# SBUF placement of the L1 weight table buffer among the kernel's early-phase, set-up and main-loop tensors

A Trainium2 kernel in raw Bass, reviewed for correctness before it was run.

## The reference

~~~python
import numpy as np
import jax
import jax.numpy as jnp
def _softmax(x, axis=-1):
    return jax.nn.softmax(x, axis=axis)
def _gelu(x):
    return jax.nn.gelu(x, approximate=True)
def _silu(x):
    return jax.nn.silu(x)
def _sigmoid(x):
    return jax.nn.sigmoid(x)
def _layernorm(x, axis=-1, eps=1e-05):
    m = jnp.mean(x, axis=axis, keepdims=True)
    v = jnp.var(x, axis=axis, keepdims=True)
    return (x - m) / jnp.sqrt(v + eps)
def _scatter_add(tgt, idx, src, axis=0):
    return tgt.at[idx].add(src)
def _segment_sum(src, seg, n):
    return jax.ops.segment_sum(src, seg, n)
kernel_name = 'mk_cond_resid_d4_seqx_r4_10edf6'
def setup_inputs(seed: int=0):
    np.random.seed(seed)
    _w = jnp.asarray
    def _rec_inputs():
        import jax
        import jax.numpy as jnp
        _rk = jax.random.key(seed)
        x = -0.003407 + 1.001 * jax.random.normal(jax.random.fold_in(_rk, 1), (32, 64, 512), jnp.float32)
        _lenS = 64 - jax.random.randint(jax.random.fold_in(_rk, 7), (32,), 0, max(1, 64 // 4) + 1, jnp.int32)
        _lenS2 = 64 - jax.random.randint(jax.random.fold_in(_rk, 8), (32,), 0, max(1, 64 // 4) + 1, jnp.int32)
        itok_Bx257_0_4111 = jax.random.randint(jax.random.fold_in(_rk, 11), (32, 257), 0, 1028, jnp.int32)
        itok_B_37_3939 = jax.random.randint(jax.random.fold_in(_rk, 12), (32,), 37, 985, jnp.int32)
        itok_B_0_7 = jax.random.randint(jax.random.fold_in(_rk, 13), (32,), 0, 8, jnp.int32)
        itok_B_0_3 = jax.random.randint(jax.random.fold_in(_rk, 14), (32,), 0, 4, jnp.int32)
        itok_B_0_6 = jax.random.randint(jax.random.fold_in(_rk, 15), (32,), 0, 7, jnp.int32)
        return (x, itok_Bx257_0_4111, itok_B_37_3939, itok_B_0_7, itok_B_0_3, itok_B_0_6)
    x, itok_Bx257_0_4111, itok_B_37_3939, itok_B_0_7, itok_B_0_3, itok_B_0_6 = _rec_inputs()
    def _L0_cond_setup():
        import jax, jax.numpy as jnp
        import numpy as np
        H, G, HD = (8, 4, 64)
        GSZ = H // G
        BLOCK = 16
        WINDOW = 256
        SCALE = 256.0 ** (-0.5)
        EPS = 1e-06
        THETA = 10000.0
        B, T, D = (16, 4, 512)
        NBLK = 257
        def _rms(x, scale):
            var = jnp.mean(x * x, axis=-1, keepdims=True)
            return x * jax.lax.rsqrt(var + EPS) * (1.0 + scale)
        def _rope(x, pos):
            half = HD // 2
            inv = 1.0 / THETA ** (jnp.arange(half, dtype=jnp.float32) / half)
            ang = pos[:, :, None].astype(jnp.float32) * inv
            cos = jnp.cos(ang)[:, None, :, :]
            sin = jnp.sin(ang)[:, None, :, :]
            x1, x2 = (x[..., :half], x[..., half:])
            return jnp.concatenate([x1 * cos - x2 * sin, x2 * cos + x1 * sin], axis=-1)
        key = jax.random.key(seed)
        ks = jax.random.split(key, 10)
        inv_d = 1.0 / np.sqrt(D)
        return {'x': jax.random.normal(ks[0], (B, T, D), jnp.float32), 'Wq': jax.random.normal(ks[1], (H * HD, D), jnp.float32) * inv_d, 'Wk': jax.random.normal(ks[2], (G * HD, D), jnp.float32) * inv_d, 'Wv': jax.random.normal(ks[3], (G * HD, D), jnp.float32) * inv_d, 'Wo': jax.random.normal(ks[4], (D, H * HD), jnp.float32) * inv_d, 'q_norm_scale': jax.random.normal(ks[5], (HD,), jnp.float32) * 0.02, 'k_norm_scale': jax.random.normal(ks[6], (HD,), jnp.float32) * 0.02, 'k_blocks': jax.random.normal(ks[7], (B * NBLK, G, BLOCK, HD), jnp.float32), 'v_blocks': jax.random.normal(ks[8], (B * NBLK, G, BLOCK, HD), jnp.float32), 'block_tables': jnp.arange(B * NBLK, dtype=jnp.int32).reshape(B, NBLK), 'kv_lens': jax.random.randint(ks[9], (B,), 0, 1024, dtype=jnp.int32)}
    _L0_cond_all = _L0_cond_setup()
    _L0_cond_in = {k: v for k, v in _L0_cond_all.items() if k in ('Wq', 'Wk', 'Wv', 'Wo', 'q_norm_scale', 'k_norm_scale', 'k_blocks', 'v_blocks')}
    del _L0_cond_all
    def _L1_cond_setup():
        import jax, jax.numpy as jnp
        import numpy as np
        B, C, D, T, N_SUBJECTS = (128, 64, 64, 512, 8)
        key = jax.random.key(seed)
        kx, ks, kw = jax.random.split(key, 3)
        x = jax.random.normal(kx, (B, C, T), dtype=jnp.float32)
        subjects = jax.random.randint(ks, (B,), 0, N_SUBJECTS, dtype=jnp.int64)
        weights = jax.random.normal(kw, (N_SUBJECTS, C, D), dtype=jnp.float32) * (1.0 / C ** 0.5)
        return {'x': x, 'subjects': subjects, 'weights': weights}
    _L1_cond_all = _L1_cond_setup()
    _L1_cond_in = {k: v for k, v in _L1_cond_all.items() if k in ('weights',)}
    del _L1_cond_all
    def _L2_cond_setup():
        import jax, jax.numpy as jnp
        import numpy as np
        B, S, D_IN, D_OUT, R, E = (8, 512, 512, 512, 16, 4)
        key = jax.random.key(seed)
        ks = jax.random.split(key, 7)
        x = jax.random.normal(ks[0], (B, S, D_IN), dtype=jnp.float32)
        W_base = jax.random.normal(ks[1], (D_OUT, D_IN), dtype=jnp.float32) * 0.02
        Wt = jax.random.normal(ks[2], (D_IN, D_IN), dtype=jnp.float32) * 0.02
        A = jax.random.normal(ks[3], (E, R, D_IN), dtype=jnp.float32) * 0.02
        B_w = jax.random.normal(ks[4], (E, D_OUT, R), dtype=jnp.float32) * 0.02
        Wp = jax.random.normal(ks[5], (D_OUT, D_OUT), dtype=jnp.float32) * 0.02
        scaling = jnp.ones((E,), dtype=jnp.float32)
        adapter_idx = jax.random.randint(ks[6], (B,), 0, E)
        return {'x': x, 'W_base': W_base, 'Wt': Wt, 'A': A, 'B_w': B_w, 'Wp': Wp, 'scaling': scaling, 'adapter_idx': adapter_idx}
    _L2_cond_all = _L2_cond_setup()
    _L2_cond_in = {k: v for k, v in _L2_cond_all.items() if k in ('W_base', 'Wt', 'A', 'B_w', 'Wp', 'scaling')}
    del _L2_cond_all
    def _L3_cond_setup():
        import jax, jax.numpy as jnp
        import numpy as np
        B, T, D_IN, D_OUT = (16, 512, 512, 512)
        N_ADAPTERS, RANK = (8, 16)
        key = jax.random.key(seed)
        k_x, k_w, k_a, k_b, k_s, k_idx = jax.random.split(key, 6)
        x = jax.random.normal(k_x, (B, T, D_IN), dtype=jnp.float32)
        W = jax.random.normal(k_w, (D_OUT, D_IN), dtype=jnp.float32) * (1.0 / np.sqrt(D_IN))
        A = jax.random.normal(k_a, (N_ADAPTERS, RANK, D_IN), dtype=jnp.float32) * 0.02
        Bm = jax.random.normal(k_b, (N_ADAPTERS, D_OUT, RANK), dtype=jnp.float32) * 0.02
        scalings = jnp.ones((N_ADAPTERS,), dtype=jnp.float32)
        adapter_idx = jax.random.randint(k_idx, (B,), 0, N_ADAPTERS, dtype=jnp.int32)
        return {'x': x, 'W': W, 'A': A, 'Bm': Bm, 'scalings': scalings, 'adapter_idx': adapter_idx}
    _L3_cond_all = _L3_cond_setup()
    _L3_cond_in = {k: v for k, v in _L3_cond_all.items() if k in ('W', 'A', 'Bm', 'scalings')}
    del _L3_cond_all
    return {'x': x, 'itok_Bx257_0_4111': itok_Bx257_0_4111, 'itok_B_37_3939': itok_B_37_3939, 'itok_B_0_7': itok_B_0_7, 'itok_B_0_3': itok_B_0_3, 'itok_B_0_6': itok_B_0_6, 'L0_cond_Wq': _L0_cond_in['Wq'], 'L0_cond_Wk': _L0_cond_in['Wk'], 'L0_cond_Wv': _L0_cond_in['Wv'], 'L0_cond_Wo': _L0_cond_in['Wo'], 'L0_cond_q_norm_scale': _L0_cond_in['q_norm_scale'], 'L0_cond_k_norm_scale': _L0_cond_in['k_norm_scale'], 'L0_cond_k_blocks': _L0_cond_in['k_blocks'], 'L0_cond_v_blocks': _L0_cond_in['v_blocks'], 'L1_cond_weights': _L1_cond_in['weights'], 'L2_cond_W_base': _L2_cond_in['W_base'], 'L2_cond_Wt': _L2_cond_in['Wt'], 'L2_cond_A': _L2_cond_in['A'], 'L2_cond_B_w': _L2_cond_in['B_w'], 'L2_cond_Wp': _L2_cond_in['Wp'], 'L2_cond_scaling': _L2_cond_in['scaling'], 'L3_cond_W': _L3_cond_in['W'], 'L3_cond_A': _L3_cond_in['A'], 'L3_cond_Bm': _L3_cond_in['Bm'], 'L3_cond_scalings': _L3_cond_in['scalings']}
def reference(x, itok_Bx257_0_4111, itok_B_37_3939, itok_B_0_7, itok_B_0_3, itok_B_0_6, L0_cond_Wq, L0_cond_Wk, L0_cond_Wv, L0_cond_Wo, L0_cond_q_norm_scale, L0_cond_k_norm_scale, L0_cond_k_blocks, L0_cond_v_blocks, L1_cond_weights, L2_cond_W_base, L2_cond_Wt, L2_cond_A, L2_cond_B_w, L2_cond_Wp, L2_cond_scaling, L3_cond_W, L3_cond_A, L3_cond_Bm, L3_cond_scalings):
    import jax
    import jax.numpy as jnp
    def _L0_cond_ref(x, Wq, Wk, Wv, Wo, q_norm_scale, k_norm_scale, k_blocks, v_blocks, block_tables, kv_lens):
        import jax, jax.numpy as jnp
        import numpy as np
        H, G, HD = (8, 4, 64)
        GSZ = H // G
        BLOCK = 16
        WINDOW = 256
        SCALE = 256.0 ** (-0.5)
        EPS = 1e-06
        THETA = 10000.0
        B, T, D = (16, 4, 512)
        NBLK = 257
        def _rms(x, scale):
            var = jnp.mean(x * x, axis=-1, keepdims=True)
            return x * jax.lax.rsqrt(var + EPS) * (1.0 + scale)
        def _rope(x, pos):
            half = HD // 2
            inv = 1.0 / THETA ** (jnp.arange(half, dtype=jnp.float32) / half)
            ang = pos[:, :, None].astype(jnp.float32) * inv
            cos = jnp.cos(ang)[:, None, :, :]
            sin = jnp.sin(ang)[:, None, :, :]
            x1, x2 = (x[..., :half], x[..., half:])
            return jnp.concatenate([x1 * cos - x2 * sin, x2 * cos + x1 * sin], axis=-1)
        Bx, Tx, _ = x.shape
        q = jnp.einsum('btd,od->bto', x, Wq).reshape(Bx, Tx, H, HD).transpose(0, 2, 1, 3)
        k = jnp.einsum('btd,od->bto', x, Wk).reshape(Bx, Tx, G, HD).transpose(0, 2, 1, 3)
        v = jnp.einsum('btd,od->bto', x, Wv).reshape(Bx, Tx, G, HD).transpose(0, 2, 1, 3)
        q = _rms(q, q_norm_scale)
        k = _rms(k, k_norm_scale)
        pos = kv_lens[:, None] + jnp.arange(Tx, dtype=jnp.int32)
        q = _rope(q, pos)
        k = _rope(k, pos)
        slot = pos // BLOCK
        off = pos % BLOCK
        blk = jnp.take_along_axis(block_tables, slot, axis=1)
        k_blocks = k_blocks.at[blk, :, off, :].set(k.transpose(0, 2, 1, 3))
        v_blocks = v_blocks.at[blk, :, off, :].set(v.transpose(0, 2, 1, 3))
        k_all = k_blocks[block_tables].transpose(0, 2, 1, 3, 4).reshape(Bx, G, -1, HD)
        v_all = v_blocks[block_tables].transpose(0, 2, 1, 3, 4).reshape(Bx, G, -1, HD)
        S = k_all.shape[2]
        qg = q.reshape(Bx, G, GSZ, Tx, HD)
        scores = jnp.einsum('bghtd,bgsd->bghts', qg, k_all) * SCALE
        kpos = jnp.arange(S, dtype=jnp.int32)
        allowed = (kpos[None, None, :] <= pos[:, :, None]) & (kpos[None, None, :] > pos[:, :, None] - WINDOW)
        scores = jnp.where(allowed[:, None, None, :, :], scores, -jnp.inf)
        p = jax.nn.softmax(scores, axis=-1)
        o = jnp.einsum('bghts,bgsd->bghtd', p, v_all).reshape(Bx, H, Tx, HD)
        o = o.transpose(0, 2, 1, 3).reshape(Bx, Tx, H * HD)
        return jnp.einsum('bto,do->btd', o, Wo)
    def _L1_cond_ref(x, subjects, weights):
        import jax, jax.numpy as jnp
        import numpy as np
        B, C, D, T, N_SUBJECTS = (128, 64, 64, 512, 8)
        w = weights[subjects]
        out = jnp.einsum('bct,bcd->bdt', x, w)
        return out
    def _L2_cond_ref(x, W_base, Wt, A, B_w, Wp, scaling, adapter_idx):
        import jax, jax.numpy as jnp
        import numpy as np
        B, S, D_IN, D_OUT, R, E = (8, 512, 512, 512, 16, 4)
        base = jnp.einsum('bsi,oi->bso', x, W_base)
        h = jnp.einsum('bsi,ji->bsj', x, Wt)
        Ab = A[adapter_idx]
        Bb = B_w[adapter_idx]
        sc = scaling[adapter_idx]
        z = jnp.einsum('bsj,brj->bsr', h, Ab)
        l = jnp.einsum('bsr,bor->bso', z, Bb)
        lora_out = jnp.einsum('bso,po->bsp', l, Wp) * sc[:, None, None]
        return base + lora_out
    def _L3_cond_ref(x, W, A, Bm, scalings, adapter_idx):
        import jax, jax.numpy as jnp
        import numpy as np
        B, T, D_IN, D_OUT = (16, 512, 512, 512)
        N_ADAPTERS, RANK = (8, 16)
        H = jnp.einsum('btd,od->bto', x, W)
        A_b = A[adapter_idx]
        B_b = Bm[adapter_idx]
        s_b = scalings[adapter_idx]
        xa = jnp.einsum('btd,brd->btr', x, A_b)
        delta = jnp.einsum('btr,bor->bto', xa, B_b)
        delta = jax.lax.stop_gradient(delta * s_b[:, None, None])
        return H + delta
    x = x + _L0_cond_ref(x, L0_cond_Wq, L0_cond_Wk, L0_cond_Wv, L0_cond_Wo, L0_cond_q_norm_scale, L0_cond_k_norm_scale, L0_cond_k_blocks, L0_cond_v_blocks, itok_Bx257_0_4111, itok_B_37_3939)
    x = x + _L1_cond_ref(x, itok_B_0_7, L1_cond_weights)
    x = x + _L2_cond_ref(x, L2_cond_W_base, L2_cond_Wt, L2_cond_A, L2_cond_B_w, L2_cond_Wp, L2_cond_scaling, itok_B_0_3)
    x = x + _L3_cond_ref(x, L3_cond_W, L3_cond_A, L3_cond_Bm, L3_cond_scalings, itok_B_0_6)
    return x
_drawn_inputs = setup_inputs
def setup_inputs(seed=0):
    import zlib
    import numpy as np
    out = dict(_drawn_inputs(seed))
    spreads = {'L2_cond_scaling': (1.0, 0.6), 'L3_cond_scalings': (1.0, 0.6)}
    factors = {'L0_cond_Wk': 9.153,
     'L0_cond_q_norm_scale': 57.143,
     'L0_cond_k_norm_scale': 64.0,
     'L2_cond_Wt': 8.0,
     'L2_cond_A': 8.0,
     'L2_cond_B_w': 8.0,
     'L2_cond_Wp': 8.0,
     'L2_cond_W_base': 5.239}
    for name, (base, spread) in spreads.items():
        noise = np.random.default_rng([zlib.crc32(name.encode()), seed]).standard_normal(out[name].shape)
        drawn = base * np.exp(spread * noise) if base else spread * noise
        out[name] = jnp.asarray(drawn.astype(out[name].dtype))
    for name, factor in factors.items():
        out[name] = (out[name] * factor).astype(out[name].dtype)
    return out
~~~

## The kernel before

This version read memory that it had not written, or went out of bounds:

~~~text
RuntimeError: Attempt to read data for sbuf tensor w1_s (id: 100) accessed memory that's potentially conflicting with
  - none (line 151, 
~~~

Parts that the change does not touch are left out, as marked.

~~~python
import concourse.bass as bass
from concourse import mybir
from contextlib import ExitStack
import numpy as np
NB, NT, D = 32, 64, 512
G, HD = 4, 64
BLOCK, WINDOW, NSLOT = 16, 256, 257
NPOOL = 16 * NSLOT
TILES = NB // 2
C = D // 128
WS = 21
NW = 5
WK = WS * BLOCK
CH = 3
KP = WK // CH
SP_ = KP // BLOCK
NE2, NE3, RANK = 4, 8, 16
STAGES = 3
NONE = 4096
NEG = 1.0e30
_WIDTHS = [[("ident", 128), ("diff", WK), ("inv", 32), ("tpos", 1), ("wpos", 1), ("hot3", NE3), ("same_u", 128),
            ("win", 1), ("toff", NW * BLOCK), ("code", 1)],
           [("order", NW * NW * NB), ("off", 1),
            ("spread", SP_ * KP), ("ones", NB)]]
CONST, NCONST = {}, [0, 0]
for _k in range(2):
    for _n, _w in _WIDTHS[_k]:
        CONST[_n] = (_k, NCONST[_k], _w)
        NCONST[_k] += _w
def constants():
    t = [np.zeros((rows, n), np.float32) for rows, n in zip((128, NB), NCONST)]
    def put(name, a):
        k, c, w = CONST[name]
        t[k][:a.shape[0], c:c + w] = a.reshape(a.shape[0], w)
    p = np.arange(128)
    put("ident", np.eye(128))
    put("diff", np.arange(WK)[None, :] - (p % NT)[:, None])
    inv = np.float32(1.0) / (np.float32(10000.0) ** (np.arange(32, dtype=np.float32) / np.float32(32)))
    put("inv", np.broadcast_to(inv.astype(np.float32), (128, 32)))
    put("tpos", (p % NT)[:, None])
    put("wpos", (WINDOW - p % NT)[:, None])
    put("hot3", (p // RANK)[:, None] == np.arange(NE3)[None, :])
    put("same_u", (p // 32 % 2)[:, None] == (p // 64)[None, :])
    put("win", (NSLOT * np.arange(NB))[:, None])
    b = np.arange(NB)
    j = np.arange(NW)
    put("order", (NW * (b[:, None, None, None] - b[None, None, None, :]) + j[None, :, None, None] - j[None, None, :, None] > 0))
    put("toff", np.broadcast_to(np.arange(NW * BLOCK), (NB, NW * BLOCK)))
    put("code", (NT * b + 1)[:, None])
    put("off", np.arange(BLOCK)[:, None])
    q = np.arange(KP)
    put("spread", (q[None, None, :] == BLOCK * np.arange(SP_)[None, :, None] + np.arange(BLOCK)[:, None, None]))
    put("ones", np.ones((NB, NB)))
    return t
class Tile:
    def __init__(self, j, c):
        self.j, self.c = j, c
    def n(self, per, plus):
        return self.j * (2 * per) + (per * self.c + plus)
    def part(self, u):
        return 2 * self.c + u
    def b(self, u, per, plus):
        return self.j * (4 * per) + (per * self.part(u) + plus)
    def ring(self, u):
        q, r = divmod(self.part(u), 4)
        return r, self.j * 48 + 48 * (q + 1)
def after(eng, sem, value):
    if not isinstance(value, int) or value > 0:
        eng.wait_ge(sem, value)
def build(nc, xt, xtok, kvrows, wkv, wq, wo, qs, ks, w1, wb, wt, a2t, b2t, wpt, s2, w3, a3t, b3t, s3,
          table, kvl, picks, const, constf, out):
    f32, i32, f16, f32r = mybir.dt.float32, mybir.dt.int32, mybir.dt.float16, mybir.dt.float32r
    ALU, ACT, AX = mybir.AluOpType, mybir.ActivationFunctionType, mybir.AxisListType.X
    ctx = ExitStack()
    with ctx:
        def sb(name, shape, dt=f32):
            return ctx.enter_context(nc.sbuf_tensor(name, shape, dt))
        def sem(name):
            return ctx.enter_context(nc.semaphore(name))
        newkv = nc.dram_tensor("newkv", [NB * NT, 2 * G * HD], f32).ap()
        newkv_t = newkv.rearrange("(n p) f -> n p f", p=128)
        cst = [sb("cst", [128, NCONST[0]]), sb("cst_few", [NB, NCONST[1]])]
        def con(name, rows=128):
            k, c, w = CONST[name]
            return cst[k][0:rows, c:c + w]
        ident = con("ident")
        w1_tab = nc.dram_tensor("w1_tab", [8, 64, 64], f32).ap()
        down2_tab = nc.dram_tensor("down2_tab", [NE2, 128, C, RANK], f32).ap()
        down3_tab = nc.dram_tensor("down3_tab", [NE3, 128, C, RANK], f32).ap()
        up2_tab = nc.dram_tensor("up2_tab", [NE3 * NE2 * RANK, 512], f32).ap()
        up3_tab = nc.dram_tensor("up3_tab", [NE3 * RANK, 512], f32).ap()
        wide = sb("wide", [128, 2, C, 512])
        wt_s, wpt_s = wide[:, 0], wide[:, 1]
        flat = wide[:].rearrange("p a c n -> p (a c n)")
        prob = [flat[:, G * WK * i:G * WK * (i + 1)].rearrange("p (g k) -> p g k", g=G) for i in range(2)]
        neg_s = flat[:, 2 * G * WK:3 * G * WK].rearrange("p (g k) -> p g k", g=G)
        windows = sb("windows", [128, 4 * CH * 512])
        kv_s = [windows[0:KP, CH * 512 * i:CH * 512 * (i + 1)].rearrange("p (c n) -> p c n", c=CH) for i in range(4)]
        same = windows[0:NB, 0:NW * WS * NB // 2].bitcast(f16).rearrange("p (j n) -> p j n", j=NW)
        rows = windows[0:BLOCK, NW * WS * NB:(NW + 2) * WS * NB].rearrange("p (k n) -> p k n", k=2)
        scl2, scl3 = sb("scl2", [128, 1]), sb("scl3", [128, 1])
        picks_s = sb("picks_s", [1, 3 * NB], i32)
        kvb = sb("kvb", [128, NB], i32)
        kvi = sb("kvi", [128, NB], i32)
        k0f, r0f = sb("k0f", [128, NB]), sb("r0f", [128, NB])
        band = sb("band", [128, NB])
        limit = sb("limit", [128, NB])
        start = sb("start", [128, NB])
        pos = sb("pos", [128, TILES])
        nscale = {"q": sb("qscale", [128, 64]), "k": sb("kscale", [128, 64])}
        costab = {"q": sb("qcos", [128, TILES, 64])}
        sintab = {"q": sb("qsin", [128, TILES, 64])}
        kvc = sb("kvc", [NB, 2], i32)
        kvcf = sb("kvcf", [NB, 3])
        first_slot = sb("first_slot", [NB, 1], i32)
        blk_i = sb("blk_i", [NB, WS], i32)
        blk = sb("blk", [NB, WS])
        cover = sb("cover", [NB, NW * BLOCK], f16)
        code = sb("code", [NB, NW * BLOCK])
        wcode = sb("wcode", [NB, NW * BLOCK], f16)
        idx_all = sb("idx_all", [KP, NB, 2 * CH], i32)
        idx_b = [sb(f"idx_b{i}", [KP, 2 * CH], i32) for i in range(4)]
        xt_s = [sb("xt_s0", [128, C, 128])]
        nr = {}
        for w, h in (("q", 8), ("k", 4)):
            nr[w] = dict(sq=[sb(f"{w}_sq{i}", [128, h, 64]) for i in range(2 if w == "k" else 1)], ss=sb(w + "_ss", [128, h]), ms=sb(w + "_ms", [128, h]),
                         rstd=sb(w + "_rstd", [128, h]), t1=sb(w + "_t1", [128, h, 64]),
                         t2=sb(w + "_t2", [128, h, 64]))
        half = sb("half", [128, 8])
        qrot = sb("qrot", [128, 512])
        negmax = sb("negmax", [128, G])
        psum_p = [sb(f"psum_p{i}", [128, G]) for i in range(2)]
        rinv = [sb(f"rinv{i}", [128, G]) for i in range(2)]
        w1i = [sb(f"w1i{i}", [128, 128]) for i in range(2)]
        m23_s = [sb(f"m23_{w}", [128, C, 512], f32r) for w in ("hi", "lo")]
        wq_s = [sb(f"wq_{w}", [128, C, 512], f32r) for w in ("hi", "lo")]
        xq_s = [sb(f"xq_{w}", [128, C, 128], f32r) for w in ("hi", "lo")]
        wo_s = [sb(f"wo_{w}", [128, C, 512], f32r) for w in ("hi", "lo")]
        qt_s = sb("qt_s", [128, 512])
        early_ctx = ctx.enter_context(ExitStack())
        def early(name, shape, dt=f32):
            return early_ctx.enter_context(nc.sbuf_tensor(name, shape, dt))
        wkv_s = early("wkv_s", [128, C, 512])
        kvo = [early(f"kvo{i}", [128, 512]) for i in range(4)]
        costab["k"], sintab["k"] = early("kcos", [128, TILES, 64]), early("ksin", [128, TILES, 64])
        xq_first = early("xq_first", [128, C, 128])
        xt_s += [early(f"xt_s{i}", [128, C, 128]) for i in range(1, 4)]
        stage = [early(f"stage{i}", [128, 512]) for i in range(STAGES)]
        setup_ctx = ctx.enter_context(ExitStack())
        def setup(name, shape, dt=f32):
            return setup_ctx.enter_context(nc.sbuf_tensor(name, shape, dt))
        ang = setup("ang", [128, TILES, 32])
        turns = setup("turns", [128, TILES, 32])
        rest = setup("rest", [128, TILES, 32])
        sinx = setup("sinx", [128, TILES, 32])
        nsinx = setup("nsinx", [128, TILES, 32])
        cosx = setup("cosx", [128, TILES, 32])
        blkd = setup("blkd", [NB, WS, NB])
        blkrow = setup("blkrow", [NB, WS, NB])
        later = setup("later", [NB, NW, NW * NB], f16)
        wt_tok = setup("wt_tok", [NB, NW * BLOCK])
        wt_ge = setup("wt_ge", [NB, NW * BLOCK])
        none = setup("none", [BLOCK, WS * NB])
        setup_ctx.close()
        wb_s = early("wb_s", [128, C, 512])
        w3_s = early("w3_s", [128, C, 512])
        b3_s = early("b3_s", [128, 512])
        a3_s = early("a3_s", [128, C, 128])
        w1_s = early("w1_s", [64, 8, 64])
        down2_s = early("down2_s", [128, NE2, C, RANK])
        down3_s = early("down3_s", [128, NE3, C, RANK])
        up2t_s = early("up2t_s", [128, C, 2, 64])
        up2_s = early("up2_s", [128, 512])
        cross = early("cross", [128, 64])
        cross_s = early("cross_s", [128, NE3, 64])
        a2_s = early("a2_s", [128, C, 64])
        b2_s = early("b2_s", [128, C, 64])
        early_ctx.close()
        up_s = [sb(f"up_s{i}", [128, 512]) for i in range(NE3 // 2)]
        xtok_s = sb("xtok_s", [128, 512])
        down_sel = [sb(f"down_sel{i}", [128, C, 64]) for i in range(2)]
        up_sel = [sb(f"up_sel{i}", [64, 512]) for i in range(2)]
        kt_s = [sb(f"kt_s{p}", [128, WK]) for p in range(2)]
        mask = [sb(f"mask{i}", [128, WK]) for i in range(2)]
        pt_s = [sb(f"pt_s{i}", [KP, CH, 128]) for i in range(G)]
        x1 = sb("x1", [128, 512])
        x2t = sb("x2t", [128, C, 128])
        x2s = [sb(f"x2_{w}", [128, C, 128], f32r) for w in ("hi", "lo")]
        ot_s = [sb(f"ot_{w}", [128, 4, 128], f32r) for w in ("hi", "lo")]
        zm = sb("zm", [64, 128])
        xo = sb("xo", [128, 512])
        gb = [ctx.enter_context(nc.psum_tensor(f"gb{i}", [128, 512], f32)) for i in range(2)]
        sbk = [ctx.enter_context(nc.psum_tensor(f"sbk{i}", [128, 512], f32)) for i in range(2)]
        tb = [ctx.enter_context(nc.psum_tensor(f"tb{i}", [128, 512], f32)) for i in range(2)]
        ob = [ctx.enter_context(nc.psum_tensor(f"ob{i}", [128, 512], f32)) for i in range(2)]
        names = """l_const l_few l_table l_kvc l_kv l_scale l_wt l_wpt l_wb l_w3 l_w1 l_scl l_picks
            set_dve blk_ready zeroed tab_ready sin_done slot_ready scale_ready qtab_ready
            blkd_ready blkrow_mm blkrow_ev covered same_ready rows0_ready later_ready lose_mm wcode_ready win_mm rows_ready
            idx_mm idx_ready down2_mm down2_ev down3_mm down3_ev up2t_mm up2t_ev up2_mm up2_ev cross_mm cross_ev cross_ready
            wb_ident w3_ident w1_ident m23_mm m23_hi m23_lo b3_scaled up_mm up_ev up_stored tabs_stored split_hi split_lo
            ka_mm k_sq k_copied k_ss k_ms k_rstd k_t2 k_n k_rot
            q_mm q_sq q_ss q_ms q_rstd q_n q_t2 q_rot qt_mm qt_ready l_xq xq_hi xq_lo
            kt_mm kt_ev s_mm mask_band mask_ready negs_ready exp_done rinv_ready prob_ready
            pt_mm pt_ev pv_mm ot_hi ot_lo idx_copied
            wo_mm x1_ready l_xtok l1_mm x2_hi x2_lo x2_ready z_mm z_ready out_mm xo_ready stored""".split()
        S = {n: sem(n) for n in names}
        l_wkv = [sem(f"l_wkv{i}") for i in range(C)]
        l_stage = [sem(f"l_stage{i}") for i in range(STAGES)]
        l_xt = [sem(f"l_xt{i}") for i in range(4)]
        kv_stored = [sem(f"kv_stored{i}") for i in range(4)]
        kv_old = [sem(f"kv_old{i}") for i in range(4)]
        kv_new = [sem(f"kv_new{i}") for i in range(4)]
        l_pick = [sem(f"l_pick{i}") for i in range(2)]
        block = ctx.enter_context(nc.Block())
        def wait_alone(eng, *waits):
            waits = [(sem, v if isinstance(v, int) else eng.snap(eng.to_reg(v)))
                     for sem, v in waits if not isinstance(v, int) or v > 0]
            if waits:
                eng.wait_ge(S["l_const"], 16)
                for sem, v in waits:
                    eng.wait_ge(sem, v)
        splits = [(w[0][:, c], w[1][:, c], src[:, c]) for w, src in ((wq_s, wq), (wo_s, wo)) for c in range(C)]
        HALF_A = TILES // 2
        def angle_table(eng, w, n):
            a, b = n // 2, n % 2
            tab, wave = ((costab, cosx), (costab, cosx), (sintab, nsinx), (sintab, sinx))[n]
            scale = nscale[w][:, 32 * (a ^ b):32 * (a ^ b) + 32].unsqueeze(1).to_broadcast([128, TILES, 32])
            return eng.tensor_tensor(tab[w][:, :, 32 * b:32 * b + 32], wave[:], scale, ALU.mult)
        @block.sync
        def _(sp):
            def load_xt(n, i):
                sp.dma_start(xt_s[i][:], xt[n]).then_inc(l_xt[i], 16)
            load_xt(0, 0)
            for c in range(C):
                sp.dma_start(wkv_s[:, c], wkv[:, c]).then_inc(l_wkv[c], 16)
            for i in range(1, 4):
                load_xt(i, i)
            for w, src in (("q", qs), ("k", ks)):
                sp.dma_start(nscale[w][:], src.partition_broadcast(128)).then_inc(S["l_scale"], 16)
            def store_kv(n):
                sp.wait_ge(S["k_rot"], n + 1)
                sp.dma_start(newkv_t[n], kvo[n % 4][:]).then_inc(kv_stored[n % 4], 16)
            pieces = [(w1_s[:], w1.rearrange("s a b -> a s b"), "l_w1")]
            pieces += [(wt_s[:, c], wt[:, c], "l_wt") for c in range(C)] + [(a2_s[:], a2t, "l_wt")]
            pieces += [(wpt_s[:, c], wpt[:, c], "l_wpt") for c in range(C)] + [(b2_s[:], b2t, "l_wpt")]
            late_pieces = [(w[:, c], src[:, c], name) for c in range(C) for w, src, name in ((wb_s, wb, "l_wb"), (w3_s, w3, "l_w3"))]
            late_pieces += [(a3_s[:], a3t, "l_w3"), (b3_s[:], b3t, "l_w3")]
            for n in range(TILES):
                if n < TILES - 4:
                    sp.wait_ge(S["ka_mm"], n + 1)
                    load_xt(n + 4, n % 4)
                if n >= 2:
                    store_kv(n - 2)
                if n == 0:
                    sp.dma_start(xq_first[:], xt[0]).then_inc(S["l_xq"], 16)
                if n == TILES - 3:
                    sp.wait_ge(S["ka_mm"], TILES - 3)
                    sp.dma_start(xt_s[0][:], xt[1]).then_inc(S["l_xq"], 16)
                i = n if n < STAGES else n - 4 if n - 4 >= STAGES else len(splits)
                if i < len(splits):
                    if i >= STAGES:
                        sp.wait_ge(S["split_lo"], i - STAGES + 1)
                    sp.dma_start(stage[i % STAGES][:], splits[i][2]).then_inc(l_stage[i % STAGES], 16)
                if n == HALF_A:
                    sp.wait_ge(S["qtab_ready"], 1)
                    sp.wait_ge(S["rows_ready"], 1)
                    sp.wait_ge(S["rows0_ready"], 1)
                    sp.wait_ge(S["later_ready"], 1)
                for dst, src, name in pieces[max(n - 1, 0):n] + late_pieces[2 * max(n - HALF_A, 0):2 * max(n - HALF_A + 1, 0)]:
                    sp.dma_start(dst, src).then_inc(S[name], 16)
            store_kv(TILES - 2)
            store_kv(TILES - 1)
            sp.wait_ge(S["w1_ident"], 1)
            sp.dma_start(w1_tab.rearrange("s a b -> a s b"), w1_s[:]).then_inc(S["tabs_stored"], 16)
            sp.wait_ge(S["down2_ev"], 1)
            sp.dma_start(down2_tab.rearrange("e p c r -> p e c r"), down2_s[:]).then_inc(S["tabs_stored"], 16)
            sp.wait_ge(S["b3_scaled"], 1)
            sp.dma_start(up3_tab, b3_s[:]).then_inc(S["tabs_stored"], 16)
            def store_tables():
                sp.wait_ge(S["down3_ev"], 1)
                sp.dma_start(down3_tab.rearrange("e p c r -> p e c r"), down3_s[:]).then_inc(S["tabs_stored"], 16)
                for e in range(NE3 // 2):
                    sp.wait_ge(S["up_ev"], e + 1)
                    sp.dma_start(up2_tab[128 * e:128 * e + 128], up_s[e][:]).then_inc(S["up_stored"], 16)
                sp.wait_ge(S["zeroed"], 1)
                sp.wait_ge(S["l_picks"], 16)
                sp.wait_ge(S["tabs_stored"], 64)
                sp.wait_ge(S["up_stored"], 16 * NE3 // 2)
            def load_xq(n, before):
                after(sp, S["xq_lo"], before)
                sp.dma_start(xt_s[0][:], xt[n]).then_inc(S["l_xq"], 16)
            def load_picked(t):
                i = t.c % 2
                for u in range(2):
                    n = t.n(2, u)
                    s, e2, e3 = (sp.value_load(picks_s[0:1, n + NB * k:n + NB * k + 1] if isinstance(n, int)
                                               else picks_s[0:1, bass.ds(n + NB * k, 1)], min_val=0, max_val=most)
                                 for k, most in enumerate((7, NE2 - 1, NE3 - 1)))
                    sp.dma_start(w1i[i][64 * u:64 * u + 64, 64 * u:64 * u + 64], w1_tab[s]).then_inc(l_pick[i], 16)
                    sp.dma_start(down_sel[i][:, :, 32 * u:32 * u + 16], down2_tab[e2]).then_inc(l_pick[i], 16)
                    sp.dma_start(down_sel[i][:, :, 32 * u + 16:32 * u + 32], down3_tab[e3]).then_inc(l_pick[i], 16)
                    sp.dma_start(up_sel[i][32 * u:32 * u + 16], up2_tab[bass.ds(e3 * 64 + e2 * 16, 16)]).then_inc(l_pick[i], 16)
                    sp.dma_start(up_sel[i][32 * u + 16:32 * u + 32], up3_tab[bass.ds(e3 * 16, 16)]).then_inc(l_pick[i], 16)
            def tile(t, first, more):
                if more:
                    load_xq(t.n(1, 2), t.n(1, 2))
                after(sp, S["x1_ready"], t.n(1, 0))
                sp.dma_start(xtok_s[:], xtok[t.n(1, 0)]).then_inc(S["l_xtok"], 16)
                if first:
                    store_tables()
                after(sp, S["out_mm"], t.n(1, -1))
                load_picked(t)
                if not first:
                    sp.wait_ge(S["xo_ready"], t.n(1, 0))
                    sp.dma_start(out[t.n(1, -1)], xo[:]).then_inc(S["stored"], 16)
            tile(Tile(0, 0), True, True)
            with sp.Fori(0, TILES // 2 - 2) as j:
                for c in (1, 2):
                    tile(Tile(j, c), False, True)
            tile(Tile(TILES // 2 - 2, 1), False, True)
            tile(Tile(TILES // 2 - 2, 2), False, False)
            tile(Tile(TILES // 2 - 1, 1), False, False)
            sp.wait_ge(S["xo_ready"], TILES)
            sp.dma_start(out[TILES - 1], xo[:]).then_inc(S["stored"], 16)
            sp.wait_ge(S["stored"], 16 * (TILES + 1))
        @block.gpsimd
        def _(pool):
            nc.gpsimd.dma_start(kvc[:, 0:1], kvl.rearrange("(b a) -> b a", a=1)).then_inc(S["l_kvc"], 16)
            nc.gpsimd.memset(half[:], -0.5)
            nc.gpsimd.memset(w1i[0][:], 0.0)
            nc.gpsimd.memset(w1i[1][:], 0.0).then_inc(S["zeroed"], 1)
            def root(w, h, value):
                pool.wait_ge(S[w + "_ms"], value)
                nc.gpsimd.tensor_tensor(nr[w]["rstd"][:], nr[w]["ms"][:], half[:, 0:h], ALU.pow).then_inc(S[w + "_rstd"], 1)
            P = nc.gpsimd
            pool.wait_ge(S["slot_ready"], 1)
            P.indirect_dma_start(blk_i[:], None, table, bass.IndirectOffsetOnAxis(ap=first_slot[:], axis=0),
                                 bounds_check=NB * NSLOT - WS, oob_is_err=False).then_inc(S["l_table"], 16)
            pool.wait_ge(S["l_table"], 16)
            P.tensor_copy(blk[:], blk_i[:]).then_inc(S["blk_ready"], 1)
            pool.wait_ge(S["blk_ready"], 1)
            pool.wait_ge(S["l_const"], 16)
            P.tensor_tensor(blkd[:], blk[:].unsqueeze(2).to_broadcast([NB, WS, NB]),
                            con("ident", NB)[:, 0:NB].unsqueeze(1).to_broadcast([NB, WS, NB]), ALU.mult).then_inc(S["blkd_ready"], 1)
            def add_identity(w, loaded, done):
                pool.wait_ge(S[loaded[0]], loaded[1])
                for c in range(C):
                    d = w[:, c, 128 * c:128 * c + 128]
                    last = P.tensor_tensor(d, d, ident, ALU.add)
                last.then_inc(S[done], 1)
            pool.wait_ge(S["blkrow_ev"], 2)
            brow = blkrow[:].rearrange("p s b -> p (s b)")
            for j in range(NW - 2, NW):
                last = P.tensor_scalar(same[:, j, :], brow, blk[:, WS - NW + j:WS - NW + j + 1], None, ALU.is_equal)
            last.then_inc(S["same_ready"], 1)
            root("k", 4, 1)
            root("k", 4, 2)
            pool.wait_ge(S["l_few"], 16)
            P.tensor_scalar(rows[:, 0, :], brow[0:BLOCK], float(BLOCK), con("off", BLOCK), ALU.mult,
                            ALU.add).then_inc(S["rows0_ready"], 1)
            root("k", 4, 3)
            pool.wait_ge(S["scale_ready"], 1)
            pool.wait_ge(S["sin_done"], 1)
            for n in range(4):
                last = angle_table(P, "q", n)
                if n == 3:
                    last.then_inc(S["qtab_ready"], 1)
                root("k", 4, n + 4)
            pool.wait_ge(S["l_w1"], 16)
            P.tensor_tensor(w1_s[:], w1_s[:], con("ident", 64)[:, 0:64].unsqueeze(1).to_broadcast([64, 8, 64]),
                            ALU.add).then_inc(S["w1_ident"], 1)
            def copy_index(t, u, k):
# ... lines 373 to 437 left out
        def _(act):
# ... lines 439 to 465 left out
            HW = WS * NB // 2
# ... lines 467 to 596 left out
        def _(dve):
# ... lines 598 to 602 left out
            V = nc.vector
# ... lines 604 to 625 left out
            MAGIC = 1.5 * 2.0 ** 23
# ... lines 627 to 699 left out
            HW = WS * NB // 2
# ... lines 701 to 830 left out
        def _(pe):
# ... lines 832 to 865 left out
            HW = WS * NB // 2
# ... lines 867 to 1086 left out
def kernel(x, itok_Bx257_0_4111, itok_B_37_3939, itok_B_0_7, itok_B_0_3, itok_B_0_6,
# ... lines 1088 to 1127 left out
    args = {n: nc.dram_tensor(n + "_dram", a.shape, mybir.dt.from_np(a.dtype), kind="ExternalInput").ap()
            for n, a in arrays.items()}
    out = nc.dram_tensor("out_dram", (TILES, 128, D), mybir.dt.float32, kind="ExternalOutput").ap()
# ... lines 1131 to 1134 left out
~~~

## The change

The L1 weights are loaded near the start of the K/V phase, while the angle and window-index scratch of the set-up region is still live. The change takes `w1_s` out of the group allocated over that scratch and makes it the first tensor of the early region. No set-up tensor, `none` included, then shares bytes with it. The load, the identity add and the store to `w1_tab` keep their order, and total SBUF use stays the same.

~~~diff
--- before.py
+++ after.py
@@ -139,8 +139,9 @@
         qt_s = sb("qt_s", [128, 512])
         early_ctx = ctx.enter_context(ExitStack())
         def early(name, shape, dt=f32):
             return early_ctx.enter_context(nc.sbuf_tensor(name, shape, dt))
+        w1_s = early("w1_s", [64, 8, 64])
         wkv_s = early("wkv_s", [128, C, 512])
         kvo = [early(f"kvo{i}", [128, 512]) for i in range(4)]
         costab["k"], sintab["k"] = early("kcos", [128, TILES, 64]), early("ksin", [128, TILES, 64])
         xq_first = early("xq_first", [128, C, 128])
@@ -165,9 +166,8 @@
         wb_s = early("wb_s", [128, C, 512])
         w3_s = early("w3_s", [128, C, 512])
         b3_s = early("b3_s", [128, 512])
         a3_s = early("a3_s", [128, C, 128])
-        w1_s = early("w1_s", [64, 8, 64])
         down2_s = early("down2_s", [128, NE2, C, RANK])
         down3_s = early("down3_s", [128, NE3, C, RANK])
         up2t_s = early("up2t_s", [128, C, 2, 64])
         up2_s = early("up2_s", [128, 512])
~~~

## The check

The check is the build for the chip, then a run in the instruction-level simulator with its race detector on. The run must end, and the outputs must be finite and agree with the reference within bounds. The ways it can end:

A. it passes
B. a data race: two accesses to the same memory (SBUF, PSUM or DRAM) that nothing orders, a PSUM bank conflict among them
C. a semaphore race: a wait that different increments can meet, or an increment or clear that is not ordered with a wait and can change what the wait sees
D. deadlock or hang: instructions wait on each other for ever, whether the build finds the cycle, the simulator stops, or the run times out
E. NaN or inf turns up in an output or on the way
F. wrong values: finite, but they differ from the reference by more than the check allows
G. a read of memory that was never written or still holds another tile's data, or an access out of bounds
H. the build refuses the kernel: no space, an operand or instruction that the hardware rules do not allow, or a check of the builder such as low-precision accumulation
I. the chip stops the program with an error

## The review, before the run

Only an allocation moves; no shown wait or instruction changes. The question is which tensors share bytes now, and whether the existing waits cover the new pairs. Offsets are bytes per partition from the start of the early region, assuming stack allocation.

**The reported conflict.** Previously `w1_s` lay at 59392..61440 and `none` at 58816..61504, a full overlap. `pieces[max(n - 1, 0):n]` issues the w1 load at n=1, long before the `HALF_A` waits that protect set-up memory. Now `w1_s` is at 0..2048 and set-up starts at 40960, so that overlap is gone.

**Space.** The early end stays at 72960, and set-up ends at 63552. No new space pressure.

**New neighbour of `w1_s`.** After `early_ctx.close()` the first allocation is `up_s = [sb(f"up_s{i}", [128, 512]) ...]`. `up_s[0]` is 2048 bytes, at 0..2048, exactly the bytes of `w1_s` (8*64*4 = 2048). Before, the four `up_s` tiles covered exactly `wkv_s` (8192 bytes). Its last reader is the `ka_mm` matmul, so the matmul chain could order that reuse.

The last reader of `w1_s` is different: `sp.dma_start(w1_tab.rearrange("s a b -> a s b"), w1_s[:]).then_inc(S["tabs_stored"], 16)`. It is issued after `store_kv(TILES - 1)`. The `up_s[0]` writer is the evacuation that raises `up_ev`, in code not shown.

To be safe, that writer must wait for the store to finish. The only wait on `tabs_stored` in view is SP's `wait_ge(S["tabs_stored"], 64)`. It stands after SP has already waited for `up_ev` 1 to 4, so it cannot protect the evacuation. `w1_ident` orders only the identity add before the store.

A partial wait would be weak too. Four DMAs share `tabs_stored`, so 16 would not identify the w1 store. The Trainium skill's DMA page says the full completion increment shows that a DMA is done.

Later SP DMAs give no obvious path either. The `l_xtok` load serves x1. The xt[2] load needs `xq_lo` at 2 and serves a later tile. Timing may put the DMA read before the write, since `up_mm` probably follows the long m23 products, but that is not an ordering.

**Other shifted pairs.**
- `xtok_s` (8192..10240) now covers the tail of `wkv_s`. SP has passed `k_rot` 16, which follows the last K matmul. Safe.
- `down_sel` and `up_sel` (10240..16384) cover `kvo[0..2]`. They covered `kvo[1..3]` before, and the same SP queue stores and reloads them. Same class of reuse as before.
- `kt_s` (16384..19072) now covers `kvo[3]`. The K transpose needs the `newkv` gather, which should wait for `kv_stored`. Plausibly ordered, but that code is hidden.
- `mask`, `pt_s` and `x1` cover `kcos`, `ksin`, `xq_first` and `xt_s1`, all consumed before tile 0 reaches them.
- `down2_s` (61440..62464) and `down3_s` (62464..64512) now lie over `none` (60864..63552). `down2_s` touched only its last 64 bytes before. The a2 load is issued at n=6, and SP requires `rows_ready` at n=8. The evacuation must follow the last use of `none`. This is second in doubt.
- `a2_s` starts at 70912, past set-up, so its early load is safe. `b2_s` follows it.

**Counts.** `tabs_stored` receives 4*16 = 64 and `up_stored` 4*16 = 64, matching their waits. `l_w1` receives one 16, matching the Pool wait. The edit adds no semaphore edge, so it creates no new deadlock.

**Numerics and shapes.** Unchanged. If the alias never collides in time, values stay right. If the evacuation ran first, the store would read bytes owned by `up_s[0]`.

**Least trust:** `up_s[0]` written over `w1_s` while the `w1_tab` store may still be reading it. A hidden wait in the evacuation code, or in what it waits for, could close this.

Chances: A 0.28, B 0.50, C 0.03, D 0.02, E 0.01, F 0.04, G 0.10, H 0.01, I 0.01.

Forecast: B

## The result

The version failed with a data race.

~~~text
RaceCondition: Single-core race (core 0)
WRITE(up_s0) without proper synchronization with prior op READ(w1_s) that updates tabs_stored to 16, but this WRITE only waited on tabs_stored >= 0. The prior op is SDMA packets on HWDGE queue of SP (qSPDynamicHW) engines 0,1,2,3,4,5,6,7,8,9,10,11,12,13,14,15 (#69 on engine 0).
Prior Instruction I-160 :  SP DMACopy wait:S[w1_ident]>=1 out=[dt.float32@w1_tab_set:[[64, 64], [4096, 8], [1, 64]]] in=[dt.float32@w1_s_set:[[512, 64], [64, 8], [1, 64]]] queue=qSPDynamicHW mode=Copy oob_is_err=True cce_op=AluOpType.bypass single_packet=False ant_dge_precooked=False  update:S[tabs_stored]+=16
Current Instruction I-2615 : DVE TensorScalarPtr wait:S[up_mm]>=1 out=[dt.float32@up_s0_set:[[512, 128], [1, 512]]] in=[dt.float32@gb1_set:[[512, 128], [1, 512]], dt.float32@scl2_set:[[1, 128], [1, 1]], dt.float32@up2_s_set:[[512, 128], [1, 512]]] op0=AluOpType.mult reverse0=False op1=AluOpType.add reverse1=False apply_transpose=False is_tensor_scalar_addr=False is_scalar_tensor_tensor=True is_tensor_tensor_scan=False negate_second_output=False  update:S[up_ev]++1
~~~

## The repair

A later version passed the same check. Against the failing version:

~~~diff
--- before.py
+++ after.py
@@ -134,25 +134,25 @@
         w1i = [sb(f"w1i{i}", [128, 128]) for i in range(2)]
         m23_s = [sb(f"m23_{w}", [128, C, 512], f32r) for w in ("hi", "lo")]
         wq_s = [sb(f"wq_{w}", [128, C, 512], f32r) for w in ("hi", "lo")]
         xq_s = [sb(f"xq_{w}", [128, C, 128], f32r) for w in ("hi", "lo")]
         wo_s = [sb(f"wo_{w}", [128, C, 512], f32r) for w in ("hi", "lo")]
         qt_s = sb("qt_s", [128, 512])
         early_ctx = ctx.enter_context(ExitStack())
         def early(name, shape, dt=f32):
             return early_ctx.enter_context(nc.sbuf_tensor(name, shape, dt))
-        w1_s = early("w1_s", [64, 8, 64])
         wkv_s = early("wkv_s", [128, C, 512])
         kvo = [early(f"kvo{i}", [128, 512]) for i in range(4)]
         costab["k"], sintab["k"] = early("kcos", [128, TILES, 64]), early("ksin", [128, TILES, 64])
         xq_first = early("xq_first", [128, C, 128])
         xt_s += [early(f"xt_s{i}", [128, C, 128]) for i in range(1, 4)]
         stage = [early(f"stage{i}", [128, 512]) for i in range(STAGES)]
+        w1_s = early("w1_s", [64, 8, 64])
         setup_ctx = ctx.enter_context(ExitStack())
         def setup(name, shape, dt=f32):
             return setup_ctx.enter_context(nc.sbuf_tensor(name, shape, dt))
         ang = setup("ang", [128, TILES, 32])
         turns = setup("turns", [128, TILES, 32])
         rest = setup("rest", [128, TILES, 32])
         sinx = setup("sinx", [128, TILES, 32])
         nsinx = setup("nsinx", [128, TILES, 32])
         cosx = setup("cosx", [128, TILES, 32])
@@ -177,22 +177,22 @@
         b2_s = early("b2_s", [128, C, 64])
         early_ctx.close()
         up_s = [sb(f"up_s{i}", [128, 512]) for i in range(NE3 // 2)]
         xtok_s = sb("xtok_s", [128, 512])
         down_sel = [sb(f"down_sel{i}", [128, C, 64]) for i in range(2)]
         up_sel = [sb(f"up_sel{i}", [64, 512]) for i in range(2)]
         kt_s = [sb(f"kt_s{p}", [128, WK]) for p in range(2)]
         mask = [sb(f"mask{i}", [128, WK]) for i in range(2)]
         pt_s = [sb(f"pt_s{i}", [KP, CH, 128]) for i in range(G)]
+        ot_s = [sb(f"ot_{w}", [128, 4, 128], f32r) for w in ("hi", "lo")]
         x1 = sb("x1", [128, 512])
         x2t = sb("x2t", [128, C, 128])
         x2s = [sb(f"x2_{w}", [128, C, 128], f32r) for w in ("hi", "lo")]
-        ot_s = [sb(f"ot_{w}", [128, 4, 128], f32r) for w in ("hi", "lo")]
         zm = sb("zm", [64, 128])
         xo = sb("xo", [128, 512])
         gb = [ctx.enter_context(nc.psum_tensor(f"gb{i}", [128, 512], f32)) for i in range(2)]
         sbk = [ctx.enter_context(nc.psum_tensor(f"sbk{i}", [128, 512], f32)) for i in range(2)]
         tb = [ctx.enter_context(nc.psum_tensor(f"tb{i}", [128, 512], f32)) for i in range(2)]
         ob = [ctx.enter_context(nc.psum_tensor(f"ob{i}", [128, 512], f32)) for i in range(2)]
         names = """l_const l_few l_table l_kvc l_kv l_scale l_wt l_wpt l_wb l_w3 l_w1 l_scl l_picks
             set_dve blk_ready zeroed tab_ready sin_done slot_ready scale_ready qtab_ready
             blkd_ready blkrow_mm blkrow_ev covered same_ready rows0_ready later_ready lose_mm wcode_ready win_mm rows_ready
~~~

## Which parts matter

Each of these was run through the same check:

- only the part of the repair at lines 150 to 150 (from `setup_ctx = ctx.enter_context(ExitStack())`) of the failing version: was refused by the build ("ValueError: Tensor name 'w1_s' already used (TensorDebugInfo(tensor_name='w1_s', format='NHC', shape=VecI64([64, 8, 64]))) /   line 1132, in kernel: build(nc, out=out, **args) /   line 150, in build: w1_s = early("w1_s", [64, 8, 64])")
- only the part of the repair at lines 186 to 186 (from `x1 = sb("x1", [128, 512])`) of the failing version: was refused by the build ("ValueError: Tensor name 'ot_hi' already used (TensorDebugInfo(tensor_name='ot_hi', format='NHC', shape=VecI64([128, 4, 128]))) /   line 1132, in kernel: build(nc, out=out, **args) /   line 190, in build: ot_s = [sb(f"ot_{w}", [128, 4, 128], f32r) for w in ("hi", "lo")]")
- the repair without its part at lines 143 to 143 (from `w1_s = early("w1_s", [64, 8, 64])`) of the failing version: was refused by the build ("ValueError: Tensor name 'w1_s' already used (TensorDebugInfo(tensor_name='w1_s', format='NHC', shape=VecI64([64, 8, 64]))) /   line 1132, in kernel: build(nc, out=out, **args) /   line 150, in build: w1_s = early("w1_s", [64, 8, 64])")
- the repair without its part at lines 189 to 189 (from `ot_s = [sb(f"ot_{w}", [128, 4, 128], f32r) for w in ("hi", "lo")]`) of the failing version: was refused by the build ("ValueError: Tensor name 'ot_hi' already used (TensorDebugInfo(tensor_name='ot_hi', format='NHC', shape=VecI64([128, 4, 128]))) /   line 1132, in kernel: build(nc, out=out, **args) /   line 190, in build: ot_s = [sb(f"ot_{w}", [128, 4, 128], f32r) for w in ("hi", "lo")]")

## Why

**The fault.** `w1_s = early("w1_s", [64, 8, 64])` became the first early tensor. Its 8 × 64 fp32 values occupy bytes 0..2048 of its partitions, counted from the start of the early region.

After `early_ctx.close()` the region is handed out again from the same start. The first new tensor is `up_s[0]`, also 2048 bytes. The two therefore share exactly the same bytes on partitions 0 to 63. Before the change, the four `up_s` tiles covered `wkv_s` instead.

**The order of events.** SP waits for `w1_ident` and then issues the DMA from `w1_s` to `w1_tab`, which raises `tabs_stored`. This is the last read of `w1_s` in the code shown.

On DVE, the reported `up_s0` write carries the wait `S[up_mm]>=1`, as the message prints. Nothing that DVE has observed says the store finished. The checker puts this as "only waited on tabs_stored >= 0", while the store brings that semaphore to 16.

The one wait on `tabs_stored` in the code shown is SP's `sp.wait_ge(S["tabs_stored"], 64)`. In SP's order it comes after the loop of `sp.wait_ge(S["up_ev"], e + 1)`, whose increments follow the `up_s` writes. It guards the later reads of the tables and cannot hold back the write.

**The repair.** Two allocation lines move, and no wait is added.

- `w1_s` goes to the end of the first early group, after `stage`. It then occupies 38912..40960, and `wkv_s` returns to 0..8192 under the four `up_s` tiles. This removes the reported pair. Set-up still starts at 40960, so the earlier overlap with `none` does not return.
- `ot_s` moves ahead of `x1`. Left in its old place, its low part would sit at 38144..40192 and overlap the new `w1_s` on 38912..40192. With the move, `w1_s` is reused by the low part of `x2s` (38144..40192), `zm` (40192..40704) and `xo` (40704..42752).

The new partners appear to suit the existing waits. In tile 0, SP runs `store_tables()` and its wait for 64 before `load_picked(t)`, which fills `w1i` from `w1_tab`. `x2s`, `zm` and `xo` appear to be products of the work that uses those picks, so their writes would come after the store completed. The consumers are in code left out, but the repaired version passed.

`ot_s` appears to belong to the attention step, before `x1`. No line shown makes that step wait for the table stores.

This is a cure by placement. The store and the `up_s` write stay unordered, but they no longer touch the same memory.

**What the runs of parts settle.** All four were refused for a duplicate name, `w1_s` or `ot_hi`, because each half of a move was applied without the other. They do not separate the two moves. Moving `w1_s` alone, with `ot_s` left in place, was not run. The address arithmetic says it would pair `w1_s` with `ot_lo`, and whether a hidden wait covers that pair is not shown.

A wait on DVE for `tabs_stored` before the `up_s[0]` write was not run either. A wait for 16 would be weak, since four DMAs share that semaphore. A wait for 64 needs the fourth store issued first, and its safety depends on code left out.

## On a chip

Yes, it could do harm: if the DVE write lands before the DMA has read the bytes it overwrites, `w1_tab` receives values from `up_s[0]`, and the L1 products that pick the affected weights come out finite but wrong. This rests on the shared addresses in the code and on the Trainium skill's pages: engines run independently unless a semaphore orders them, and a DMA is known to be finished only at its full completion count. How often the timing would collide on a chip is not shown.

## The review in hindsight

The forecast was right, and so was the mechanism. The deciding step was laying out bytes after `early_ctx.close()` and finding that `up_s[0]` sits at 0..2048, "exactly the bytes of `w1_s`". The review then asked who reads `w1_s` last and found the SP store. It ruled out the one wait in view by noting that SP's `tabs_stored` wait "stands after SP has already waited for `up_ev` 1 to 4, so it cannot protect the evacuation". It left a hidden wait in the evacuation code open. The message confirms the pair: the DVE writer's printed wait is on `up_mm`, and it had waited on `tabs_stored` only to 0.

One real gap is the list of shifted pairs. Of the tensors allocated after the release it stops at `x1` and leaves out `x2t`, `x2s`, `ot_s`, `zm` and `xo`, which also lie over other early or set-up bytes after the shift. The repair reorders this tail, so it needed the same arithmetic. The gap did not affect the forecast.

## What to carry to other kernels

When a tensor moves inside a stack-allocated region that is released and reused, list its new byte neighbours in every later life of the region, not only the overlap the move was meant to remove. For each new pair, find the last accesses to the old tensor on every engine, DMA reads included, and the wait by which the new writer learns that each has finished. A wait on another engine that can pass only after the new write does not order that write after the old read. Where no wait exists, a place whose next owner is written only after an existing wait may serve, but any tensors displaced or newly overlapped by that move need the same check.
